# A change to a kernel

A Trainium2 kernel in Tile for eight cores. Each change is traced through the code before it is run; then its result is given, and at the end why.

## The inputs

From the reference program:

~~~python
kernel_name = 'mk_cond_seq_d1_seqx_r2_88543b'
~~~

The reference program's inputs, by name, type and shape, before any split over the cores:

~~~text
x: bfloat16 [4, 1024, 512]
cond_1024: bfloat16 [4, 512]
L0_cond_ln_g: bfloat16 [512]
L0_cond_ln_b: bfloat16 [512]
L0_cond_Wg: bfloat16 [512, 512]
L0_cond_bg: bfloat16 [512]
L0_cond_Wb: bfloat16 [512, 512]
L0_cond_bb: bfloat16 [512]
L0_cond_Wqkv: bfloat16 [1536, 512]
L0_cond_bqkv: bfloat16 [1536]
L0_cond_Wp: bfloat16 [512, 512]
L0_cond_bp: bfloat16 [512]
L0_cond_W1: bfloat16 [2048, 512]
L0_cond_b1: bfloat16 [2048]
L0_cond_W2: bfloat16 [512, 2048]
L0_cond_b2: bfloat16 [512]
~~~

## The kernel

This version passes the check below.

~~~python
import concourse.bass as bass
import concourse.tile as tile
from concourse import mybir
from concourse.libnrt import (
    PhysicalAddress,
    get_dma_mask_from_physical,
    logical_to_physical_core_id,
)
from concourse.masks import make_identity
BF = mybir.dt.bfloat16
F32 = mybir.dt.float32
ACTF = mybir.ActivationFunctionType
ALU = mybir.AluOpType
POOL = mybir.EngineType.Pool
SP = mybir.EngineType.SP
PE = mybir.EngineType.PE
ACT = mybir.EngineType.Activation
DVE = mybir.EngineType.DVE
EPS = 1e-5
SHIFT = 56.0
LOW, HIGH = 1e-36, 1e32
SECTIONS = [(0, 3, g) for g in range(3)] + [(t, 1, 3) for t in range(3)] + [(3, 1, g) for g in range(4)]
INV = 1.0 / 512.0 ** 0.5
def input_shard_spec():
    return {
        "x": (("core_a", "core_b"), "hbm", None),
        "cond_1024": (("core_a", "core_b"), None),
    }
def _peer(arm, rank):
    lg = arm.logical - arm.logical % 8 + rank
    phys = logical_to_physical_core_id(lg, arm.node_id_4)
    pa = PhysicalAddress.from_phys(phys, node_id=arm.node_id_4)
    mask = get_dma_mask_from_physical(arm.pa.phys, phys)
    return pa.pnc, pa.rid, mask
def kernel(tc, ins, outs):
    nc = tc.nc
    with (
        tc.sbuf_pool(name="const", bufs=1) as cp,
        tc.sbuf_pool(name="pbuf", bufs=8) as pp,
        tc.sbuf_pool(name="work", bufs=2) as wp,
        tc.psum_pool(name="ps_s", bufs=1) as ps_s,
        tc.psum_pool(name="ps_o", bufs=1) as ps_o,
        tc.psum_pool(name="ps_m", bufs=1) as ps_m,
    ):
        k = _Kernel()
        k.tc, k.nc, k.ins, k.out = tc, nc, ins, outs[0]
        k.cp, k.pp, k.wp, k.ps_s, k.ps_o, k.ps_m = cp, pp, wp, ps_s, ps_o, ps_m
        k.KV = [[cp.tile([128, 512 + 4 * 132], BF, name=f"kv{s}{g}") for g in range(4)] for s in range(2)]
        k.rx = [cp.tile([128, 7, 512], BF, name=f"rx{t}") for t in range(3)]
        k.rx3 = [cp.tile([128, 7, 256], BF, name=f"rx3{t}") for t in range(2)]
        k.flags = cp.tile([128, 8, 1], F32, name="flags")
        k.rxf = nc.dram_tensor("rxf", [7, 128, 4, 512], BF)
        k.yf = cp.tile([128, 4, 512], BF, name="yf")
        k.y = [cp.tile([128, 512], BF, name=f"y{t}") for t in range(3)]
        k.y3 = [cp.tile([128, 256], BF, name=f"y3{t}") for t in range(2)]
        with tc.collective(
            replica_groups=[list(range(8))],
            shared_outs=[t[:] for t in k.KV[1] + k.rx + k.rx3 + [k.flags]] + [k.rxf[:, :, :, :]],
            sems=11,
        ) as cc:
            k.cc = cc
            with tc.manual_schedule(engines={PE, ACT, DVE, POOL}):
                k.held, k.used = set(), [0, 1]
                k.head()
                k.main()
                k.guard()
class _Kernel:
    def W(self, n):
        return self.ins["L0_cond_" + n]
    def head(self):
        tc, nc, cp, wp = self.tc, self.nc, self.cp, self.wp
        W = self.W
        x, cond = self.ins["x"], self.ins["cond_1024"]
        wg = cp.tile([128, 4, 512], BF, name="wg")
        wb = cp.tile([128, 4, 512], BF, name="wb")
        wp_n = self.wp_n = cp.tile([128, 4, 512], BF, name="wp_n")
        wq_n = self.wq_n = cp.tile([128, 4, 3, 512], BF, name="wq_n")
        xs = self.xs = cp.tile([128, 4, 512], BF, name="xs")
        condb = cp.tile([128, 512], BF, name="condb")
        vecs = cp.tile([4, 4 * 128 + 384], BF, name="vecs")
        bpb = self.bpb = cp.tile([128, 512], BF, name="bpb")
        xr = x[0, :, :].rearrange("(t p) d -> p t d", p=128)
        wqr = W("Wqkv")[:, :].rearrange("(t p c) d -> p t c d", t=4, c=3)
        nat = lambda n: W(n)[:, :].rearrange("(t p) d -> p t d", p=128)
        v4 = lambda n: W(n)[:].rearrange("(t p) -> t p", t=4)
        epst = cp.tile([128, 1], F32, name="epst")
        nc.vector.memset(epst[:], EPS)
        warm = cp.tile([128, 1], F32, name="warm")
        nc.scalar.activation(warm[:], epst[:], ACTF.Exp)
        nc.scalar.dma_start(out=condb[:], in_=cond[0:1, :].partition_broadcast(128))
        for i, n in enumerate(("ln_g", "bg", "ln_b", "bb")):
            nc.scalar.dma_start(out=vecs[:, i * 128:(i + 1) * 128], in_=v4(n))
        for t0, t1 in ((0, 1), (1, 2), (2, 4)):
            nc.sync.dma_start(out=xs[:, t0:t1, :], in_=xr[:, t0:t1, :])
        nc.sync.dma_start(out=wg[:], in_=nat("Wg"))
        nc.sync.dma_start(out=wq_n[:, 0, 0:2, :], in_=wqr[:, 0, 0:2, :])
        nc.sync.dma_start(out=vecs[:, 512:896], in_=v4("bqkv"))
        nc.sync.dma_start(out=wb[:], in_=nat("Wb"))
        nc.sync.dma_start(out=wq_n[:, 0, 2, :], in_=wqr[:, 0, 2, :])
        for g in range(1, 4):
            nc.sync.dma_start(out=wq_n[:, g, :, :], in_=wqr[:, g, :, :])
        nc.sync.dma_start(out=wp_n[:], in_=nat("Wp"))
        nc.sync.dma_start(out=bpb[:], in_=W("bp")[:].rearrange("(o d) -> o d", o=1).partition_broadcast(128))
        zer = self.zer = cp.tile([128, 512], BF, name="zer")
        nc.vector.memset(zer[:], 0.0)
        ident = self.ident = cp.tile([128, 128], BF, name="ident")
        make_identity(nc, ident[:])
        ident4 = ident[0:4, 0:4]
        ones1 = self.ones1 = cp.tile([1, 128], BF, name="ones1")
        nc.vector.memset(ones1[:], 1.0)
        for g in range(4):
            vv = self.KV[0][g][:, 512:].rearrange("p (t h e) -> p t h e", t=4, h=4)
            nc.vector.memset(vv[:, :, :, 32:33], 1.0)
        nhalf = self.nhalf = cp.tile([128, 4], F32, name="nhalf")
        nc.vector.memset(nhalf[:], -0.5)
        wT = self.wT = [[cp.tile([128, 4, 128], BF, name=f"wT{g}{c}") for c in range(3)] for g in range(4)]
        hT = self.hT = [cp.tile([128, 512], BF, name=f"hT{k}") for k in range(4)]
        self.qT = [cp.tile([128, 512], BF, name=f"qT{g}") for g in range(4)]
        self.qb = [cp.tile([128, 1], F32, name=f"qb{g}") for g in range(4)]
        self.vb = [cp.tile([128, 1], F32, name=f"vb{g}") for g in range(4)]
        gam = cp.tile([128, 4], F32, name="gam")
        ga = cp.tile([128, 4], F32, name="ga")
        ba = self.ba = cp.tile([128, 4], F32, name="ba")
        A = self.A = cp.tile([128, 4], F32, name="A")
        C = self.C = cp.tile([128, 4], F32, name="C")
        Cb = self.Cb = cp.tile([128, 4], BF, name="Cb")
        mv = cp.tile([128, 4, 2], F32, name="mv")
        ve = cp.tile([128, 4], F32, name="ve")
        rstd = cp.tile([128, 4], F32, name="rstd")
        xh = [cp.tile([128, 512], BF, name=f"xh{t}") for t in range(4)]
        gm = self.gm = [cp.tile([128, 512], BF, name=f"gm{t}") for t in range(4)]
        nmr = cp.tile([128, 2], F32, name="nmr")
        vT = cp.tile([128, 28], F32, name="vT")
        lng, bg, lnb, bb = (vT[:, i * 4:(i + 1) * 4] for i in range(4))
        self.bq, self.bv = vT[:, 16:20], vT[:, 24:28]
        def accum(src, dst):
            jk = wp.tile([128, 512], BF, name="jk", tag="jk")
            nc.scalar.activation(jk[:], src, ACTF.Copy, accum_out=dst)
        st = [wp.tile([128, 6], F32, name=f"st{t}") for t in range(4)]
        for p in (0, 2):
            for t in (p, p + 1):
                nc.vector.bn_stats(out=st[t][:], in_=xs[:, t, :])
            if p:
                nc.vector.scalar_tensor_tensor(out=nmr[:], in0=mv[:, 0:2, 0], scalar=-1.0, in1=rstd[:, 0:2],
                                               op0=ALU.mult, op1=ALU.mult)
            for t in (p, p + 1):
                nc.vector.bn_aggr(out=mv[:, t, :], in_=st[t][:])
            nc.vector.tensor_scalar(out=ve[:, p:p + 2], in0=mv[:, p:p + 2, 1], scalar1=EPS, scalar2=None, op0=ALU.add)
            nc.gpsimd.tensor_tensor(out=rstd[:, p:p + 2], in0=ve[:, p:p + 2], in1=nhalf[:, 0:2], op=ALU.pow)
        def dot(src, dst):
            jv = wp.tile([128, 512], BF, name="jv", tag="jv")
            nc.vector.scalar_tensor_tensor(out=jv[:], in0=src, scalar=1.0, in1=condb[:],
                                           op0=ALU.mult, op1=ALU.mult, accum_out=dst)
        for t in (0, 1):
            nc.scalar.activation(xh[t][:], xs[:, t, :], ACTF.Identity, scale=rstd[:, t:t + 1], bias=nmr[:, t:t + 1])
        for t in (1, 2):
            nc.vector.tensor_mul(out=gm[t][:], in0=wg[:, t, :], in1=condb[:])
            accum(gm[t][:], ga[:, t:t + 1])
        dot(wg[:, 3, :], ga[:, 3:4])
        for t in (2, 3):
            nc.vector.tensor_scalar(out=xh[t][:], in0=xs[:, t, :], scalar1=mv[:, t, 0:1],
                                    scalar2=rstd[:, t:t + 1], op0=ALU.subtract, op1=ALU.mult)
        dot(wg[:, 0, :], ga[:, 0:1])
        self.busy(14)
        th = [self.ps_s.tile([128, 3 - i, 1024], BF, name=f"th{i}", tag=f"s{3 - i}") for i in range(2)]
        vps = self.ps_o.tile([128, 512], BF, name="vps", tag="o")
        bq3 = vecs[:, 512:896].rearrange("t (p c) -> t p c", c=3)
        def xT(t):
            for k in range(4):
                nc.tensor.transpose(th[k % 2][:, k // 2, t * 128:(t + 1) * 128],
                                    xh[t][:, k * 128:(k + 1) * 128], ident[:])
        xT(0)
        xT(1)
        tw, _ = self.mtile([128, 2, 4, 128], BF)
        for c in (0, 1):
            for k in range(4):
                nc.tensor.transpose(tw[:, c, k, :], wq_n[:, 0, c, k * 128:(k + 1) * 128], ident[:])
        for i in range(4):
            nc.tensor.transpose(vps[:, i * 4:(i + 1) * 4], vecs[:, i * 128:(i + 1) * 128], ident4)
        for c in range(3):
            nc.tensor.transpose(vps[:, 16 + c * 4:20 + c * 4], bq3[:, :, c], ident4)
        xT(2)
        xT(3)
        nc.vector.tensor_copy(out=vT[:], in_=vps[:, 0:28])
        for c in (0, 1):
            nc.scalar.activation(wT[0][c][:], tw[:, c, :, :], ACTF.Copy)
        nc.vector.tensor_add(out=gam[:], in0=ga[:], in1=bg)
        nc.vector.tensor_mul(out=A[:], in0=gam[:], in1=lng)
        qw, _ = self.mtile([128, 512], F32)
        for k in range(4):
            nc.tensor.matmul(qw[:], lhsT=wT[0][0][:, k, :], rhs=wb[:, k, :], start=(k == 0), stop=(k == 3))
        hsrc = lambda k: th[k % 2][:, k // 2, 0:512]
        for k in (0, 2, 3):
            nc.vector.tensor_scalar(out=hT[k][:], in0=hsrc(k), scalar1=A[:, k:k + 1], scalar2=None, op0=ALU.mult)
        nc.scalar.activation(hT[1][:], hsrc(1), ACTF.Copy, scale=A[:, 1:2])
        for t in range(4):
            nc.gpsimd.tensor_mul(out=gm[t][:], in0=wb[:, t, :], in1=condb[:])
        pj = [self.ps_s.tile([128, 3 - i, 512], F32, name=f"pj{i}", tag=f"s{3 - i}")[:, 0, :] for i in range(2)]
        for k in (0, 1, 2, 3):
            nc.tensor.matmul(pj[0], lhsT=wT[0][1][:, k, :], rhs=hT[k][:], start=(k == 0), stop=(k == 3))
        for k in (0, 1, 2, 3):
            nc.tensor.matmul(pj[1], lhsT=wT[0][0][:, k, :], rhs=hT[k][:], start=(k == 0), stop=(k == 3))
        t1 = self.t1 = cp.tile([128, 4], F32, name="t1")
        t1b = cp.tile([128, 4], BF, name="t1b")
        qd = cp.tile([128, 1], F32, name="qd")
        jq = wp.tile([128, 512], BF, name="jv", tag="jv")
        nc.vector.tensor_mul(out=t1[:], in0=gam[:], in1=lnb)
        nc.vector.tensor_add(out=t1[:], in0=t1[:], in1=bb)
        nc.vector.tensor_copy(out=t1b[:], in_=t1[:])
        nc.vector.scalar_tensor_tensor(out=jq[:], in0=qw[:], scalar=1.0, in1=condb[:],
                                       op0=ALU.mult, op1=ALU.mult, accum_out=qd[:])
        nc.vector.tensor_add(out=qd[:], in0=qd[:], in1=self.bq[:, 0:1])
        qv = self.mtile([128, 512], F32)[0]
        for k in range(4):
            nc.tensor.matmul(qv[:, 0:1], lhsT=wT[0][0][:, k, :], rhs=t1b[:, k:k + 1], start=(k == 0), stop=(k == 3))
        tv = self.ps_o.tile([128, 4, 128], BF, name="tv", tag="o")
        for k in range(4):
            nc.tensor.transpose(tv[:, k, :], wq_n[:, 0, 2, k * 128:(k + 1) * 128], ident[:])
        nc.vector.tensor_add(out=self.qb[0][:], in0=qv[:, 0:1], in1=qd[:])
        nc.scalar.activation(self.KV[0][0][:, 0:512], pj[0], ACTF.Copy)
        nc.scalar.activation(wT[0][2][:], tv[:], ACTF.Copy)
        nc.vector.tensor_scalar(out=self.qT[0][:, 0:256], in0=pj[1][:, 0:256], scalar1=self.qb[0][:], scalar2=None,
                                op0=ALU.add)
        nc.scalar.activation(self.qT[0][:, 256:512], pj[1][:, 256:512], ACTF.Identity, bias=self.qb[0][:])
        self.v0 = self.proj_pieces(0, 2)
        for f in self.v0[:2]:
            f()
    def beta(self):
        nc, cp = self.nc, self.cp
        A, C = self.A, self.C
        for t in range(4):
            jv = self.wp.tile([128, 512], BF, name="jv", tag="jv")
            nc.vector.tensor_scalar(out=jv[:], in0=self.gm[t][:], scalar1=1.0, scalar2=0.0, op0=ALU.mult, op1=ALU.add,
                                    accum_out=self.ba[:, t:t + 1])
        nc.vector.tensor_add(out=self.Cb[:], in0=self.ba[:], in1=self.t1[:])
        nc.vector.tensor_add(out=C[:], in0=self.ba[:], in1=self.t1[:])
        scr = nc.dram_tensor("ac_scr", [2, 512], F32)
        self.Abc = cp.tile([128, 512], F32, name="Abc")
        self.Cbc = cp.tile([128, 512], F32, name="Cbc")
        for i, (v, dst) in enumerate(((A, self.Abc), (C, self.Cbc))):
            nc.sync.dma_start(out=scr[i, :].rearrange("(k p) -> p k", p=128), in_=v[:])
            nc.sync.dma_start(out=dst[:], in_=scr[i:i + 1, :].partition_broadcast(128))
    def mtile(self, shape, dtype, hold=False):
        b = min((b for b in range(2) if b not in self.held), key=lambda b: self.used[b])
        if hold:
            self.held.add(b)
        self.touch(b)
        return self.ps_m.tile(shape, dtype, name=f"m{b}", tag=f"m{b}"), b
    def touch(self, b):
        self.used[b] = max(self.used) + 1
    def busy(self, n):
        for _ in range(n):
            w, _ = self.mtile([128, 512], F32)
            self.nc.tensor.matmul(w[:], lhsT=self.zer[:, 0:128], rhs=self.zer[:], start=True, stop=True,
                                  skip_group_check=True)
    def bias_mm(self, g, b, which=(0, 2)):
        nc = self.nc
        for i in which:
            for k in range(4):
                nc.tensor.matmul(b[:, i:i + 1], lhsT=self.wT[g][i][:, k, :], rhs=self.Cb[:, k:k + 1],
                                 start=(i == which[0] and k == 0), stop=(k == 3), skip_group_check=True)
        if 0 in which:
            nc.vector.tensor_add(out=self.qb[g][:], in0=b[:, 0:1], in1=self.bq[:, g:g + 1])
        if 2 in which:
            nc.vector.tensor_scalar(out=self.vb[g][:], in0=b[:, 2:3], scalar1=self.bv[:, g:g + 1], scalar2=INV,
                                    op0=ALU.add, op1=ALU.mult)
    def send_kv(self, g):
        cc = self.cc
        for arm in self.tc.SwitchCoreId([POOL]):
            pid, rid, mask = _peer(arm, (arm.logical % 8) ^ 1)
            cc.remote_dma(self.KV[1][g][:], self.KV[0][g][:], remote_sem=cc.sems[g], pid=pid, routing_id=rid,
                          dma_engine_mask=mask)
        cc.wait_inc(cc.sems[g], 16, acquire=[self.KV[1][g][:]])
    def wT_piece(self, g, c):
        nc = self.nc
        m, _ = self.mtile([128, 4, 128], BF)
        for k in range(4):
            nc.tensor.transpose(m[:, k, :], self.wq_n[:, g, c, k * 128:(k + 1) * 128], self.ident[:])
        nc.vector.tensor_copy(out=self.wT[g][c][:], in_=m[:])
    def wpT_piece(self, c):
        nc = self.nc
        m, _ = self.mtile([128, 512], BF)
        for d in range(4):
            nc.tensor.transpose(m[:, d * 128:(d + 1) * 128], self.wp_n[:, d, c * 128:(c + 1) * 128], self.ident[:])
        nc.vector.tensor_copy(out=self.wpT[:, c, :], in_=m[:])
    def bias_piece(self, g, which=(0, 2)):
        self.bias_mm(g, self.mtile([128, 256], F32)[0], which)
    def proj_pieces(self, g, c):
        nc, st = self.nc, {}
        def piece(j):
            if j == 0:
                st["m"], st["b"] = self.mtile([128, 512], F32, hold=True)
            m = st["m"]
            self.touch(st["b"])
            if j == 3:
                self.held.remove(st["b"])
            if c < 2:
                nc.tensor.matmul(m[:], lhsT=self.wT[g][c][:, j, :], rhs=self.hT[j][:], start=(j == 0), stop=(j == 3))
            else:
                for k in range(4):
                    nc.tensor.matmul(m[:, j * 128:(j + 1) * 128], lhsT=self.hT[k][:, j * 128:(j + 1) * 128],
                                     rhs=self.wT[g][2][:, k, :], start=(j == 0 and k == 0), stop=(k == 3),
                                     skip_group_check=True)
            if j == 3:
                if c == 0:
                    nc.vector.tensor_scalar(out=self.qT[g][:], in0=m[:], scalar1=self.qb[g][:],
                                            scalar2=None, op0=ALU.add)
                elif c == 1:
                    nc.vector.tensor_copy(out=self.KV[0][g][:, 0:512], in_=m[:])
                else:
                    vv = self.KV[0][g][:, 512:].rearrange("p (t h e) -> p t h e", t=4, h=4)
                    nc.vector.tensor_copy(out=vv[:, :, :, 0:32], in_=m[:].rearrange("p (t h e) -> p t h e", t=4, h=4))
                    self.send_kv(g)
        return [lambda j=j: piece(j) for j in range(4)]
    def oT_piece(self, g):
        nc = self.nc
        m, _ = self.mtile([128, 512], BF)
        for t in range(3):
            nc.tensor.transpose(m[:, t * 128:(t + 1) * 128], self.o_sb[:, t, g * 128:(g + 1) * 128], self.ident[:])
        nc.vector.tensor_scalar(out=self.oT[g][:], in0=m[:, 0:384], scalar1=INV, scalar2=self.vb[g][:],
                                op0=ALU.mult, op1=ALU.add)
    def out_pieces(self, t):
        nc, wp, st = self.nc, self.wp, {}
        h1 = lambda: st["h1"][:]
        def mm(c):
            if c == 0:
                st["m"], st["b"] = self.mtile([128, 512], F32, hold=True)
            self.touch(st["b"])
            if c == 3:
                self.held.remove(st["b"])
            nc.tensor.matmul(st["m"][:], lhsT=self.oTs(t, c), rhs=self.wpT[:, c, :],
                             start=(c == 0), stop=(c == 3))
            if c == 3:
                st["h1"] = wp.tile([128, 512], F32, name="h1", tag="h1")
                nc.vector.tensor_add(out=h1(), in0=st["m"][:], in1=self.xb[:, t, :])
        def stats():
            nm = ("st2", 6), ("mv2", 2), ("r2", 1), ("u", 512), ("hc", 512)
            for name, w in nm:
                st[name] = wp.tile([128, w], F32, name=name, tag=name)
            nc.vector.bn_stats(out=st["st2"][:], in_=h1())
            nc.vector.bn_aggr(out=st["mv2"][:], in_=st["st2"][:])
            nc.vector.tensor_scalar(out=st["r2"][:], in0=st["mv2"][:, 1:2], scalar1=EPS, scalar2=None, op0=ALU.add)
            nc.gpsimd.tensor_tensor(out=st["r2"][:], in0=st["r2"][:], in1=self.nhalf[:, 0:1], op=ALU.pow)
            nc.gpsimd.tensor_add(out=st["hc"][:], in0=h1(), in1=self.Cbc[:])
        def scale():
            nc.vector.scalar_tensor_tensor(out=st["u"][:], in0=h1(), scalar=st["mv2"][:, 0:1], in1=self.Abc[:],
                                           op0=ALU.subtract, op1=ALU.mult)
        def last():
            nc.vector.scalar_tensor_tensor(out=self.y[t][:], in0=st["u"][:], scalar=st["r2"][:], in1=st["hc"][:],
                                           op0=ALU.mult, op1=ALU.add)
            nc.sync.dma_start(out=self.out[0, t * 128:(t + 1) * 128, :], in_=self.y[t][:])
            self.to_rank0([(self.rx[t], self.y[t], self.cc.sems[4 + t], t, slice(0, 512))])
        return [lambda c=c: mm(c) for c in range(4)] + [stats, scale, last]
    def to_rank0(self, parts):
        nc, cc = self.nc, self.cc
        ov = self.out[:, :, :].rearrange("b (s t p) d -> p (b s) t d", s=2, t=4)
        for arm in self.tc.SwitchCoreId([POOL, SP]):
            r = arm.logical % 8
            if r:
                pid, rid, mask = _peer(arm, 0)
                for rx, y, sem, t, cols in parts:
                    cc.remote_dma(rx[:, r - 1, :], y[:], remote_sem=sem, pid=pid, routing_id=rid, dma_engine_mask=mask)
            else:
                total = sum(_peer(arm, k)[2].bit_count() for k in range(1, 8))
                for rx, y, sem, t, cols in parts:
                    cc.wait_inc(sem, total, acquire=[rx[:]])
                    nc.sync.dma_start(out=ov[:, 1:8, t, cols], in_=rx[:])
    def slots(self):
        fills = []
        for sec, (q0, nq, g) in enumerate(SECTIONS):
            cells = [(s, kt, q) for s in (0, 1) for kt in range(4) for q in range(nq)]
            for i in range(0, len(cells), 4):
                runs = []
                for s, kt, q in cells[i:i + 4]:
                    if runs and runs[-1][:2] == [s, kt]:
                        runs[-1][3] += 1
                    else:
                        runs.append([s, kt, q, 1])
                fills += [(sec, g, h, runs) for h in range(4)]
        res = []
        while fills:
            n = 3 - len(res) % 2
            res.append(fills[:n])
            fills = fills[n:]
        return res
    def qk(self, i, sl):
        nc = self.nc
        nb = 3 - i % 2
        s = self.ps_s.tile([128, nb, 512], F32, name="s", tag=f"s{nb}")
        for b, (sec, g, h, runs) in enumerate(sl):
            c0 = 0
            for src, kt, q, n in runs:
                qc = (SECTIONS[sec][0] + q) * 128
                nc.tensor.matmul(
                    s[:, b, c0:c0 + n * 128],
                    lhsT=self.KV[src][g][32 * h:32 * h + 32, kt * 128:(kt + 1) * 128],
                    rhs=self.qT[g][32 * h:32 * h + 32, qc:qc + n * 128],
                    start=True, stop=True, tile_position=(32 * h, 0), skip_group_check=True)
                c0 += n * 128
        p = self.pp.tile([128, 3, 512], BF, name="p", tag="p")
        n = len(sl)
        nc.scalar.activation(p[:, 0:n, :], s[:, 0:n, :], ACTF.Exp, bias=-SHIFT)
        return [(f, p, b) for b, f in enumerate(sl)]
    def pv(self, f, p, b):
        nc = self.nc
        sec, g, h, runs = f
        cells = 32 * SECTIONS[sec][1]
        if sec not in self.left:
            self.left[sec] = cells
            self.o = self.ps_o.tile([128, 512], F32, name="o", tag="o")
        j = 0
        for src, kt, q, n in runs:
            vv = self.KV[src][g][:, 512:].rearrange("p (t h e) -> p t h e", t=4, h=4)[:, kt, h, :]
            for qq in range(q, q + n):
                c0 = qq * 132 + h * 33
                nc.tensor.matmul(self.o[:, c0:c0 + 33], lhsT=p[:, b, j * 128:(j + 1) * 128], rhs=vv,
                                 start=(self.left[sec] == cells), stop=(self.left[sec] == 1),
                                 skip_group_check=True)
                self.left[sec] -= 1
                j += 1
        if self.left[sec] == 0:
            self.normalize(*SECTIONS[sec])
            return True
        return False
    def normalize(self, q0, nq, g):
        nc, wp = self.nc, self.wp
        oc = wp.tile([128, 3, 4, 33], F32, name="oc", tag="oc")
        rc = self.rc[:, q0:q0 + nq, g, :, :]
        osb = self.o_sb[:, q0:q0 + nq, g * 128:(g + 1) * 128].rearrange("p q (h e) -> p q h e", h=4)
        ov = self.o[:, 0:nq * 132].rearrange("p (q h e) -> p q h e", q=nq, h=4)
        if nq > 1:
            nc.vector.tensor_copy(out=oc[:, 0:nq], in_=ov)
            nc.vector.reciprocal(out=rc, in_=oc[:, 0:nq, :, 32:33])
            nc.gpsimd.tensor_mul(out=osb, in0=oc[:, 0:nq, :, 0:32], in1=rc.to_broadcast([128, nq, 4, 32]))
        else:
            nc.vector.reciprocal(out=rc, in_=ov[:, :, :, 32:33])
            nc.vector.tensor_mul(out=osb, in0=ov[:, :, :, 0:32], in1=rc.to_broadcast([128, nq, 4, 32]))
    def main(self):
        nc, cp = self.nc, self.cp
        self.left = {}
        self.o_sb = cp.tile([128, 4, 512], BF, name="o_sb")
        self.oT = [cp.tile([128, 384], BF, name=f"oT{g}") for g in range(3)]
        self.oT1 = {(t, g): cp.tile([128, 128], BF, name=f"oT{t}{g}")
                    for t, g in [(0, 3), (1, 3), (2, 3), (3, 0), (3, 1), (3, 2), (3, 3)]}
        self.rc = cp.tile([128, 4, 4, 4, 1], F32, name="rc")
        self.wpT = cp.tile([128, 4, 512], BF, name="wpT")
        self.xb = cp.tile([128, 3, 512], F32, name="xb")
        slots = self.slots()
        n = len(slots)
        chain, single = [], []
        put = lambda i, f: single.append((i, f))
        run = []
        chain += [(0, f) for f in self.v0[2:]]
        run += [self.beta]
        run += [lambda c=c: self.wT_piece(1, c) for c in (1, 0, 2)]
        run += [lambda: self.bias_piece(0, (2,)), lambda: self.bias_piece(1)]
        nv = len(run)
        for g in (1, 2, 3):
            for c in (1, 0, 2):
                a = self.proj_pieces(g, c)
                if c == 1 and g > 1:
                    a.insert(1, lambda g=g: self.bias_piece(g))
                if g < 3:
                    a.insert(-2, lambda g=g, c=c: self.wT_piece(g + 1, c))
                else:
                    a.insert(-2, lambda c=c: self.wpT_piece(c))
                run += a
        for i, f in enumerate(run):
            chain.append((1 if i < nv else 2 + (i - nv) * 26 // (len(run) - nv), f))
        chain.append((29, lambda: self.wpT_piece(3)))
        for i in (28, 30, 31, 32, 33, 34, 37, 40, 41, 44, 45, 46):
            put(i + 0.9, lambda: self.busy(1))
        for g, i in enumerate((13, 22, 32)):
            put(i, lambda g=g: self.oT_piece(g))
        def xb(t):
            nc.gpsimd.tensor_add(out=self.xb[:, t, :], in0=self.xs[:, t, :], in1=self.bpb[:])
        for t in range(3):
            put(16 + 3 * t, lambda t=t: xb(t))
        put(30, self.tail_rows)
        for t, i in enumerate((34, 37, 41)):
            put(i, lambda t=t: self.tr1(t, 3))
            pc = self.out_pieces(t)
            chain += [(i + 1 + j // 2, pc[j]) for j in range(4)]
            for j in range(3):
                put(i + 2.5 + j, pc[4 + j])
        put(45, lambda: self.tr1(3, 0))
        put(47, lambda: self.tr1(3, 1))
        b = self.base_pieces()
        for j, i in zip((0, 1, 2, 4, 5, 6, 7, 3, 8), (45, 46, 46, 48, 48, 49, 49, 50, 50)):
            chain.append((i, b[j]))
        single.sort(key=lambda e: e[0])
        queue, hold = [], None
        for i in range(n):
            new = self.qk(i, slots[i])
            if hold is not None and i > hold[1]:
                hold = None
            while queue and queue[0][3] <= i - 2:
                f, p, b, _ = queue[0]
                if hold is not None and f[0] != hold[0]:
                    break
                queue.pop(0)
                if self.pv(f, p, b):
                    hold = f[0], i + (SECTIONS[f[0]][1] == 1)
            queue += [(f, p, b, i) for f, p, b in new]
            while True:
                c, d = (bool(q) and q[0][0] <= i for q in (chain, single))
                if not c and not d:
                    break
                (single if d and (self.held or not c) else chain).pop(0)[1]()
        for _, fn in sorted(chain + single, key=lambda e: e[0]):
            fn()
        self.tail(queue)
    def tail_rows(self):
        nc, cp = self.nc, self.cp
        r = cp.tile([1, 512], F32, name="bc_r")
        self.bc_hi = cp.tile([1, 512], BF, name="bc_hi")
        self.bc_lo = cp.tile([1, 512], BF, name="bc_lo")
        nc.vector.tensor_add(out=r[:], in0=self.Cbc[0:1, :], in1=self.bpb[0:1, :])
        nc.vector.tensor_copy(out=self.bc_hi[:], in_=r[:])
        nc.vector.tensor_sub(out=self.bc_lo[:], in0=r[:], in1=self.bc_hi[:])
    def base_pieces(self):
        nc = self.nc
        self.h = {}
        def mm(j, lhsT, rhs):
            first = j not in self.h
            if first:
                self.h[j], _ = self.mtile([128, 512], F32, hold=True)
            nc.tensor.matmul(self.h[j][:], lhsT=lhsT[:], rhs=rhs, start=first, stop=False)
        res = []
        for j in range(2):
            res.append(lambda j=j: mm(j, self.ident, self.xs[:, 3, :]))
            if j == 0:
                res.append(lambda: mm(0, self.ones1, self.bpb[0:1, :]))
            else:
                res.append(lambda: mm(1, self.ones1, self.bc_hi[:]))
                res.append(lambda: mm(1, self.ones1, self.bc_lo[:]))
            for g in range(2):
                res.append(lambda j=j, g=g: mm(j, self.oT1[3, g], self.wpT[:, g, :]))
        return res
    def oTs(self, t, g):
        return self.oT[g][:, t * 128:(t + 1) * 128] if t < 3 and g < 3 else self.oT1[t, g][:]
    def tr1(self, t, g, tag=None):
        nc = self.nc
        m = self.ps_s.tile([128, 128], BF, name="t3", tag=tag) if tag else self.mtile([128, 128], BF)[0]
        nc.tensor.transpose(m[:], self.o_sb[:, t, g * 128:(g + 1) * 128], self.ident[:])
        nc.vector.tensor_scalar(out=self.oTs(t, g), in0=m[:], scalar1=INV, scalar2=self.vb[g][:],
                                op0=ALU.mult, op1=ALU.add)
    def tail(self, queue):
        nc, wp = self.nc, self.wp
        last = queue[-1][3]
        free = f"s{2 + last % 2}"
        while queue and queue[0][3] < last:
            f, p, b, _ = queue.pop(0)
            self.pv(f, p, b)
        def pr(g):
            for j in range(2):
                nc.tensor.matmul(self.h[j][:], lhsT=self.oTs(3, g), rhs=self.wpT[:, g, :], start=False, stop=(g == 3))
        self.tr1(3, 2, free)
        while queue:
            f, p, b, _ = queue.pop(0)
            self.pv(f, p, b)
        pr(2)
        self.tr1(3, 3, free)
        pr(3)
        self.flag()
        ha, hb = self.h[0], self.h[1]
        halves = [slice(0, 256), slice(256, 512)]
        st = wp.tile([128, 6], F32, name="st3")
        mv2 = wp.tile([128, 2], F32, name="mv3")
        r2 = wp.tile([128, 1], F32, name="r3")
        u = wp.tile([128, 512], F32, name="u3")
        nc.vector.bn_stats(out=st[:], in_=ha[:])
        nc.vector.bn_aggr(out=mv2[:], in_=st[:])
        nc.vector.tensor_scalar(out=r2[:], in0=mv2[:, 1:2], scalar1=EPS, scalar2=None, op0=ALU.add)
        nc.gpsimd.tensor_tensor(out=r2[:], in0=r2[:], in1=self.nhalf[:, 0:1], op=ALU.pow)
        inc = self.cc.remote_dma_broadcast_einops(self.flags[:], self.mine[:], remote_sem=self.cc.sems[9],
                                                  repeat="R p f -> S p R f")
        nc.vector.scalar_tensor_tensor(out=u[:], in0=ha[:], scalar=mv2[:, 0:1], in1=self.Abc[:],
                                       op0=ALU.subtract, op1=ALU.mult)
        for j, cs in enumerate(halves):
            nc.vector.scalar_tensor_tensor(out=self.y3[j][:], in0=u[:, cs], scalar=r2[:], in1=hb[:, cs],
                                           op0=ALU.mult, op1=ALU.add)
            nc.sync.dma_start(out=self.out[0, 384:512, cs], in_=self.y3[j][:])
        self.to_rank0([(self.rx3[j], self.y3[j], self.cc.sems[7 + j], 3, halves[j]) for j in range(2)])
        self.cc.wait_inc(self.cc.sems[9], inc, acquire=[self.flags[:]])
    def flag(self):
        nc, cp = self.nc, self.cp
        rc = self.rc[:, :, :, :, :].rearrange("p a b c o -> p (a b c o)")
        cl = cp.tile([128, 64], F32, name="cl")
        ne = cp.tile([128, 64], F32, name="ne")
        self.mine = cp.tile([128, 1], F32, name="mine")
        nc.vector.tensor_scalar(out=cl[:], in0=rc, scalar1=LOW, scalar2=HIGH, op0=ALU.max, op1=ALU.min)
        nc.vector.scalar_tensor_tensor(out=ne[:], in0=rc, scalar=1.0, in1=cl[:], op0=ALU.mult, op1=ALU.not_equal,
                                       accum_out=self.mine[:])
    def guard(self):
        tc, nc, cp = self.tc, self.nc, self.cp
        tot = cp.tile([128, 1], BF, name="tot")
        one = cp.tile([128, 1], BF, name="one")
        bad = cp.tile([1, 1], mybir.dt.int32, name="bad")
        nc.vector.memset(one[:], 1.0)
        with nc.allow_low_precision("only zero or not matters"):
            nc.vector.reduce_sum(out=tot[:], in_=self.flags[:, :, 0], axis=mybir.AxisListType.X)
        m = self.ps_o.tile([1, 1], F32, name="cnt", tag="o")
        nc.tensor.matmul(m[:], lhsT=tot[:], rhs=one[:], start=True, stop=True)
        nc.vector.tensor_copy(out=bad[:], in_=m[:])
        rv = nc.values_load(bad[:], engines=[PE, ACT, DVE, POOL, SP])
        with tc.If(rv > 0, preferred_fallthrough_block=False):
            self.fallback()
    def fallback(self):
        nc, wp = self.nc, self.wp
        for t in range(4):
            for g in range(4):
                for h in range(4):
                    self.exact_head(t, g, h)
                m = self.ps_m.tile([128, 128], BF, name="m0", tag="m0")
                nc.tensor.transpose(m[:], self.o_sb[:, t, g * 128:(g + 1) * 128], self.ident[:])
                nc.vector.tensor_scalar(out=self.oTs(t, g), in0=m[:], scalar1=INV, scalar2=self.vb[g][:],
                                        op0=ALU.mult, op1=ALU.add)
            m = self.ps_m.tile([128, 512], F32, name="m1", tag="m1")
            for g in range(4):
                nc.tensor.matmul(m[:], lhsT=self.oTs(t, g), rhs=self.wpT[:, g, :], start=(g == 0), stop=(g == 3))
            h1 = wp.tile([128, 512], F32, name="h1", tag="h1")
            hc = wp.tile([128, 512], F32, name="hc", tag="hc")
            u = wp.tile([128, 512], F32, name="u", tag="u")
            st = wp.tile([128, 6], F32, name="st2", tag="st2")
            mv = wp.tile([128, 2], F32, name="mv2", tag="mv2")
            r2 = wp.tile([128, 1], F32, name="r2", tag="r2")
            nc.vector.tensor_add(out=h1[:], in0=self.xs[:, t, :], in1=self.bpb[:])
            nc.vector.tensor_add(out=h1[:], in0=m[:], in1=h1[:])
            nc.vector.bn_stats(out=st[:], in_=h1[:])
            nc.vector.bn_aggr(out=mv[:], in_=st[:])
            nc.vector.tensor_scalar(out=r2[:], in0=mv[:, 1:2], scalar1=EPS, scalar2=None, op0=ALU.add)
            nc.gpsimd.tensor_tensor(out=r2[:], in0=r2[:], in1=self.nhalf[:, 0:1], op=ALU.pow)
            nc.vector.tensor_add(out=hc[:], in0=h1[:], in1=self.Cbc[:])
            nc.vector.scalar_tensor_tensor(out=u[:], in0=h1[:], scalar=mv[:, 0:1], in1=self.Abc[:],
                                           op0=ALU.subtract, op1=ALU.mult)
            nc.vector.scalar_tensor_tensor(out=self.yf[:, t, :], in0=u[:], scalar=r2[:], in1=hc[:],
                                           op0=ALU.mult, op1=ALU.add)
            nc.sync.dma_start(out=self.out[0, t * 128:(t + 1) * 128, :], in_=self.yf[:, t, :])
        ov = self.out[:, :, :].rearrange("b (s t p) d -> p (b s) t d", s=2, t=4)
        sem, cc = self.cc.sems[10], self.cc
        for arm in self.tc.SwitchCoreId([POOL, SP]):
            r = arm.logical % 8
            if r:
                pid, rid, mask = _peer(arm, 0)
                cc.remote_dma(self.rxf[r - 1, :, :, :], self.yf[:], remote_sem=sem, pid=pid, routing_id=rid,
                              dma_engine_mask=mask)
            else:
                total = sum(_peer(arm, k)[2].bit_count() for k in range(1, 8))
                cc.wait_inc(sem, total, acquire=[self.rxf[:, :, :, :]])
                for t in range(4):
                    nc.sync.dma_start(out=ov[:, 1:8, t, :], in_=self.rxf[:, :, t, :].rearrange("r p d -> p r d"))
    def exact_head(self, t, g, h):
        nc, wp = self.nc, self.wp
        hs = slice(32 * h, 32 * h + 32)
        s = self.ps_s.tile([128, 2, 512], F32, name="sx", tag="s3")
        for src in range(2):
            nc.tensor.matmul(s[:, src, :], lhsT=self.qT[g][hs, t * 128:(t + 1) * 128], rhs=self.KV[src][g][hs, 0:512],
                             start=True, stop=True, tile_position=(32 * h, 0))
        mx = wp.tile([128, 1], F32, name="mx", tag="mx")
        nc.vector.reduce_max(out=mx[:], in_=s[:], axis=mybir.AxisListType.XY)
        nc.vector.tensor_scalar(out=mx[:], in0=mx[:], scalar1=-1.0, scalar2=None, op0=ALU.mult)
        p = self.pp.tile([128, 3, 512], BF, name="p", tag="p")
        nc.scalar.activation(p[:, 0:2, :], s[:], ACTF.Exp, bias=mx[:])
        pt = self.ps_s.tile([128, 8, 128], BF, name="pt", tag="s2")
        for j in range(8):
            nc.tensor.transpose(pt[:, j, :], p[:, j // 4, (j % 4) * 128:(j % 4 + 1) * 128], self.ident[:])
        pT = self.pp.tile([128, 3, 512], BF, name="p", tag="p")
        nc.vector.tensor_copy(out=pT[:, 0:2, :], in_=pt[:].rearrange("p (a b) c -> p a (b c)", a=2))
        o = self.ps_o.tile([128, 33], F32, name="ox", tag="o")
        for j in range(8):
            vv = self.KV[j // 4][g][:, 512:].rearrange("p (t h e) -> p t h e", t=4, h=4)[:, j % 4, h, :]
            nc.tensor.matmul(o[:], lhsT=pT[:, j // 4, (j % 4) * 128:(j % 4 + 1) * 128], rhs=vv,
                             start=(j == 0), stop=(j == 7))
        rl = wp.tile([128, 1], F32, name="rl", tag="rl")
        nc.vector.reciprocal(out=rl[:], in_=o[:, 32:33])
        c0 = g * 128 + h * 32
        nc.vector.tensor_scalar(out=self.o_sb[:, t, c0:c0 + 32], in0=o[:, 0:32], scalar1=rl[:], scalar2=None,
                                op0=ALU.mult)
~~~

## The check

Each version is built for the chip and then run in the instruction-level simulator with its race detector on. The run must end, and the outputs must be finite and agree with the reference within bounds. A version can fail by a data race, a semaphore race, a deadlock, NaN or inf, wrong values, a read of memory that it has not written, or a refusal by the build. The simulator fills memory that was never written with NaN and refuses most reads of bytes that still belong to an earlier tile. Tile gives a tile its slot at its first write; tiles of one tag take their slots in the order in which the code first writes them, while other ready work may be reordered; a deadlock over slots is found when the kernel is built. The race detector takes semaphore waits and drains, with what follows from them, as order. Queue order serves between TensorE's matmuls and transposes, except in the row-tile case below; on another engine it does not order a compute instruction's write after an earlier compute instruction's read, whatever the distance. It also counts as data races, when nothing orders them, two engines on one PSUM bank and 32-partition quadrant, reads included; two matmuls from different row tiles of one tiling mode into one bank and quadrant; and two Pool instructions in which different Q7 cores both read or both write the same 16 partitions, the cores being counted from each operand's start partition. A wait on an engine's compute instruction covers its earlier compute instructions. Most reads of SBUF or PSUM bytes last written under another tensor's name are refused, padding included.

## Change 1, to the kernel above

~~~diff
--- before.py
+++ after.py
@@ -87,9 +87,10 @@
         nc.vector.memset(epst[:], EPS)
         warm = cp.tile([128, 1], F32, name="warm")
         nc.scalar.activation(warm[:], epst[:], ACTF.Exp)
-        nc.scalar.dma_start(out=condb[:], in_=cond[0:1, :].partition_broadcast(128))
         for i, n in enumerate(("ln_g", "bg", "ln_b", "bb")):
             nc.scalar.dma_start(out=vecs[:, i * 128:(i + 1) * 128], in_=v4(n))
+            if i == 0:
+                nc.scalar.dma_start(out=condb[:], in_=cond[0:1, :].partition_broadcast(128))
         for t0, t1 in ((0, 1), (1, 2), (2, 4)):
             nc.sync.dma_start(out=xs[:, t0:t1, :], in_=xr[:, t0:t1, :])
         nc.sync.dma_start(out=wg[:], in_=nat("Wg"))
@@ -151,77 +152,82 @@
             jv = wp.tile([128, 512], BF, name="jv", tag="jv")
             nc.vector.scalar_tensor_tensor(out=jv[:], in0=src, scalar=1.0, in1=condb[:],
                                            op0=ALU.mult, op1=ALU.mult, accum_out=dst)
+        vps = self.ps_o.tile([128, 512], BF, name="vps", tag="o")
+        bq3 = vecs[:, 512:896].rearrange("t (p c) -> t p c", c=3)
+        self.busy(14)
+        for i in range(4):
+            nc.tensor.transpose(vps[:, i * 4:(i + 1) * 4], vecs[:, i * 128:(i + 1) * 128], ident4)
         for t in (0, 1):
             nc.scalar.activation(xh[t][:], xs[:, t, :], ACTF.Identity, scale=rstd[:, t:t + 1], bias=nmr[:, t:t + 1])
         for t in (1, 2):
             nc.vector.tensor_mul(out=gm[t][:], in0=wg[:, t, :], in1=condb[:])
             accum(gm[t][:], ga[:, t:t + 1])
-        dot(wg[:, 3, :], ga[:, 3:4])
+        nc.vector.tensor_copy(out=vT[:, 0:16], in_=vps[:, 0:16])
         for t in (2, 3):
             nc.vector.tensor_scalar(out=xh[t][:], in0=xs[:, t, :], scalar1=mv[:, t, 0:1],
                                     scalar2=rstd[:, t:t + 1], op0=ALU.subtract, op1=ALU.mult)
+        dot(wg[:, 3, :], ga[:, 3:4])
         dot(wg[:, 0, :], ga[:, 0:1])
-        self.busy(14)
         th = [self.ps_s.tile([128, 3 - i, 1024], BF, name=f"th{i}", tag=f"s{3 - i}") for i in range(2)]
-        vps = self.ps_o.tile([128, 512], BF, name="vps", tag="o")
-        bq3 = vecs[:, 512:896].rearrange("t (p c) -> t p c", c=3)
+        hps = [th[0][:, 0, :], th[1][:, 0, :], th[0][:, 1, :], th[0][:, 2, :]]
         def xT(t):
             for k in range(4):
-                nc.tensor.transpose(th[k % 2][:, k // 2, t * 128:(t + 1) * 128],
-                                    xh[t][:, k * 128:(k + 1) * 128], ident[:])
+                nc.tensor.transpose(hps[k][:, t * 128:(t + 1) * 128], xh[t][:, k * 128:(k + 1) * 128], ident[:])
         xT(0)
-        xT(1)
         tw, _ = self.mtile([128, 2, 4, 128], BF)
         for c in (0, 1):
             for k in range(4):
                 nc.tensor.transpose(tw[:, c, k, :], wq_n[:, 0, c, k * 128:(k + 1) * 128], ident[:])
-        for i in range(4):
-            nc.tensor.transpose(vps[:, i * 4:(i + 1) * 4], vecs[:, i * 128:(i + 1) * 128], ident4)
+        xT(1)
+        xT(2)
+        xT(3)
         for c in range(3):
             nc.tensor.transpose(vps[:, 16 + c * 4:20 + c * 4], bq3[:, :, c], ident4)
-        xT(2)
-        xT(3)
-        nc.vector.tensor_copy(out=vT[:], in_=vps[:, 0:28])
         for c in (0, 1):
             nc.scalar.activation(wT[0][c][:], tw[:, c, :, :], ACTF.Copy)
+        nc.scalar.activation(vT[:, 16:28], vps[:, 16:28], ACTF.Copy)
         nc.vector.tensor_add(out=gam[:], in0=ga[:], in1=bg)
         nc.vector.tensor_mul(out=A[:], in0=gam[:], in1=lng)
+        t1 = self.t1 = cp.tile([128, 4], F32, name="t1")
+        t1b = cp.tile([128, 4], BF, name="t1b")
+        qd = cp.tile([128, 1], F32, name="qd")
+        nc.gpsimd.tensor_mul(out=t1[:], in0=gam[:], in1=lnb)
+        nc.gpsimd.tensor_add(out=t1[:], in0=t1[:], in1=bb)
+        nc.gpsimd.tensor_copy(out=t1b[:], in_=t1[:])
         qw, _ = self.mtile([128, 512], F32)
         for k in range(4):
             nc.tensor.matmul(qw[:], lhsT=wT[0][0][:, k, :], rhs=wb[:, k, :], start=(k == 0), stop=(k == 3))
-        hsrc = lambda k: th[k % 2][:, k // 2, 0:512]
+        tv = self.ps_o.tile([128, 4, 128], BF, name="tv", tag="o")
+        for k in range(4):
+            nc.tensor.transpose(tv[:, k, :], wq_n[:, 0, 2, k * 128:(k + 1) * 128], ident[:])
         for k in (0, 2, 3):
-            nc.vector.tensor_scalar(out=hT[k][:], in0=hsrc(k), scalar1=A[:, k:k + 1], scalar2=None, op0=ALU.mult)
-        nc.scalar.activation(hT[1][:], hsrc(1), ACTF.Copy, scale=A[:, 1:2])
+            nc.vector.tensor_scalar(out=hT[k][:], in0=hps[k][:, 0:512], scalar1=A[:, k:k + 1], scalar2=None,
+                                    op0=ALU.mult)
+        nc.scalar.activation(hT[1][:], hps[1][:, 0:512], ACTF.Copy, scale=A[:, 1:2])
+        nc.scalar.activation(wT[0][2][:], tv[:], ACTF.Copy)
         for t in range(4):
             nc.gpsimd.tensor_mul(out=gm[t][:], in0=wb[:, t, :], in1=condb[:])
-        pj = [self.ps_s.tile([128, 3 - i, 512], F32, name=f"pj{i}", tag=f"s{3 - i}")[:, 0, :] for i in range(2)]
+        pk = self.ps_s.tile([128, 3, 512], F32, name="pk", tag="s3")[:, 0, :]
         for k in (0, 1, 2, 3):
-            nc.tensor.matmul(pj[0], lhsT=wT[0][1][:, k, :], rhs=hT[k][:], start=(k == 0), stop=(k == 3))
-        for k in (0, 1, 2, 3):
-            nc.tensor.matmul(pj[1], lhsT=wT[0][0][:, k, :], rhs=hT[k][:], start=(k == 0), stop=(k == 3))
-        t1 = self.t1 = cp.tile([128, 4], F32, name="t1")
-        t1b = cp.tile([128, 4], BF, name="t1b")
-        qd = cp.tile([128, 1], F32, name="qd")
+            nc.tensor.matmul(pk, lhsT=wT[0][1][:, k, :], rhs=hT[k][:], start=(k == 0), stop=(k == 3))
         jq = wp.tile([128, 512], BF, name="jv", tag="jv")
-        nc.vector.tensor_mul(out=t1[:], in0=gam[:], in1=lnb)
-        nc.vector.tensor_add(out=t1[:], in0=t1[:], in1=bb)
-        nc.vector.tensor_copy(out=t1b[:], in_=t1[:])
         nc.vector.scalar_tensor_tensor(out=jq[:], in0=qw[:], scalar=1.0, in1=condb[:],
                                        op0=ALU.mult, op1=ALU.mult, accum_out=qd[:])
         nc.vector.tensor_add(out=qd[:], in0=qd[:], in1=self.bq[:, 0:1])
+        pq = self.ps_s.tile([128, 2, 512], F32, name="pq", tag="s2")[:, 0, :]
         qv = self.mtile([128, 512], F32)[0]
         for k in range(4):
-            nc.tensor.matmul(qv[:, 0:1], lhsT=wT[0][0][:, k, :], rhs=t1b[:, k:k + 1], start=(k == 0), stop=(k == 3))
-        tv = self.ps_o.tile([128, 4, 128], BF, name="tv", tag="o")
+            nc.tensor.matmul(qv[:, 256:257], lhsT=wT[0][0][:, k, :], rhs=t1b[:, k:k + 1], start=(k == 0), stop=(k == 3))
         for k in range(4):
-            nc.tensor.transpose(tv[:, k, :], wq_n[:, 0, 2, k * 128:(k + 1) * 128], ident[:])
-        nc.vector.tensor_add(out=self.qb[0][:], in0=qv[:, 0:1], in1=qd[:])
-        nc.scalar.activation(self.KV[0][0][:, 0:512], pj[0], ACTF.Copy)
-        nc.scalar.activation(wT[0][2][:], tv[:], ACTF.Copy)
-        nc.vector.tensor_scalar(out=self.qT[0][:, 0:256], in0=pj[1][:, 0:256], scalar1=self.qb[0][:], scalar2=None,
+            nc.tensor.matmul(pq[:, 0:256], lhsT=wT[0][0][:, k, :], rhs=hT[k][:, 0:256], start=(k == 0), stop=(k == 3))
+        nc.vector.tensor_add(out=self.qb[0][:], in0=qv[:, 256:257], in1=qd[:])
+        pr = self.mtile([128, 256], F32)[0]
+        for k in range(4):
+            nc.tensor.matmul(pr[:], lhsT=wT[0][0][:, k, :], rhs=hT[k][:, 256:512], start=(k == 0), stop=(k == 3))
+        nc.scalar.activation(self.KV[0][0][:, 0:512], pk, ACTF.Copy)
+        nc.vector.tensor_scalar(out=self.qT[0][:, 0:256], in0=pq[:, 0:256], scalar1=self.qb[0][:], scalar2=None,
                                 op0=ALU.add)
-        nc.scalar.activation(self.qT[0][:, 256:512], pj[1][:, 256:512], ACTF.Identity, bias=self.qb[0][:])
+        nc.scalar.activation(self.qT[0][:, 256:512], pr[:], ACTF.Identity, bias=self.qb[0][:])
         self.v0 = self.proj_pieces(0, 2)
         for f in self.v0[:2]:
             f()
@@ -449,24 +455,24 @@
         n = len(slots)
         chain, single = [], []
         put = lambda i, f: single.append((i, f))
-        run = []
         chain += [(0, f) for f in self.v0[2:]]
-        run += [self.beta]
-        run += [lambda c=c: self.wT_piece(1, c) for c in (1, 0, 2)]
-        run += [lambda: self.bias_piece(0, (2,)), lambda: self.bias_piece(1)]
-        nv = len(run)
-        for g in (1, 2, 3):
+        chain.append((1, lambda: self.wT_piece(1, 1)))
+        for g, i0, i1 in ((1, 2, 10), (2, 10, 19), (3, 19, 28)):
+            run = []
             for c in (1, 0, 2):
                 a = self.proj_pieces(g, c)
                 if c == 1 and g > 1:
                     a.insert(1, lambda g=g: self.bias_piece(g))
+                if g == 1 and c == 1:
+                    a.insert(2, lambda: self.wT_piece(1, 0))
+                    a += [self.beta, lambda: self.wT_piece(1, 2), lambda: self.bias_piece(0, (2,)),
+                          lambda: self.bias_piece(1)]
                 if g < 3:
-                    a.insert(-2, lambda g=g, c=c: self.wT_piece(g + 1, c))
+                    a.insert(-2 if g > 1 or c != 1 else 3, lambda g=g, c=c: self.wT_piece(g + 1, c))
                 else:
                     a.insert(-2, lambda c=c: self.wpT_piece(c))
                 run += a
-        for i, f in enumerate(run):
-            chain.append((1 if i < nv else 2 + (i - nv) * 26 // (len(run) - nv), f))
+            chain += [(i0 + j * (i1 - i0) // len(run), f) for j, f in enumerate(run)]
         chain.append((29, lambda: self.wpT_piece(3)))
         for i in (28, 30, 31, 32, 33, 34, 37, 40, 41, 44, 45, 46):
             put(i + 0.9, lambda: self.busy(1))
~~~

### Trace

1. The hunks, in the diff's order.
 - DMA hunk: the `condb` load moves behind the first `vecs` load on the scalar queue.
 - Head: `vps` (tag `o`), `busy(14)` and the four vector transposes move up. `vT[:, 0:16]` is copied on DVE and `vT[:, 16:28]` on ACT, and `dot(wg[:, 3, :])` moves.
 - `hps` remaps the four h transposes over `th` (tags `s3`, `s2`). `xT(1)` to `xT(3)` follow the `tw` transposes.
 - `t1` and `t1b` move to Pool. `tv` and `wT[0][2]` come earlier.
 - `pj` becomes `pk` (`s3`), `pq` (`s2`, columns 0:256) and `pr` (an `mtile`). `qv` uses column 256.
 - Main: the chain for g = 1, 2, 3 is placed by ranges 2–10, 10–19 and 19–28, with `beta`, the wT pieces and the bias pieces inserted in g = 1.

2. The `condb` move. Its readers (`tensor_mul` into `gm`, `dot`, the `jq` product, the Pool multiplies) come later in the code and `condb` has one writer, so a tracked dependency covers them. This closes.

3. Names used early. `busy` reads `zer`, and the transposes read `ident4`; both are set above. `self.held, self.used` are set before `head()`. The sources `vecs[:, 0:512]` are loaded by the scalar DMAs. All are written before use.

4. `vps` and its bank. Could DVE's read of columns 0:16 and ACT's read of 16:28 meet in one bank? PE writes 0:16, DVE runs `tensor_copy(out=vT[:, 0:16], ...)`, PE then writes `vps[:, 16 + c * 4:20 + c * 4]`, and ACT reads 16:28. The PE write to the same bank of the same tile comes after the DVE read, and dependencies are kept per bank within a tensor, so it waits for that read. ACT's read then waits for the PE write. The two reads are ordered through PE.

 Each transpose writes four bf16 at unit step from an even column, so every pair is an aligned word, as the Trainium skill's PSUM page demands for 2-byte transposes. ACT and DVE may read bf16 in PSUM, and the output is fp32 in SBUF.

5. Can the in-order queues now form a cycle?
 - PE: busy, vps 0:16, xT(0), tw, xT(1..3), bq3, qw, tv, pk, qv, pq, pr, v0.
 - DVE: gm1, gm2, vT copy, xh2, xh3, dots, gam, A, hT0/2/3, jq, qd, qb, qT.
 - ACT: xh0, xh1, accums, wT00, wT01, vT copy, hT1, wT02, KV, qT.
 - Pool: rstd, t1, t1b, gm.

 DVE's vT copy needs only vps 0:16, which precedes xT(0) on PE. xT(2) needs xh2, behind that copy. bq3 needs the copy. ACT's wT needs tw and its own accums, which need gm1 and gm2. qw needs wT00. `tv` needs both vps readers; ACT's copy stands before hT1 and waits only for bq3. pk needs hT: hT1 waits for A and th, and A waits for `ga` and vT. Every edge points backward; no cycle.

6. Tag `o` has one buffer. `vps` is followed by `tv`, whose reader is `wT[0][2]` on ACT, and later by `o` in `pv`. Each first write comes after the previous tile's readers in code.

7. `th` layout. `hps` is th0 bank 0, th1 bank 0, th0 bank 1, th0 bank 2; a row of 1024 bf16 is 2048 bytes, one bank, and th0 has three. `xT(t)` writes columns t*128 for t = 0..3, so 0:512 is fully written and the reads take `hps[k][:, 0:512]`. hT0, hT2 and hT3 (DVE) read th0, hT1 (ACT) reads th1: separate banks. `pk` takes `s3` after th0's readers and `pq` takes `s2` after hT1. No fault here.

8. The `mtile` rotation. `used = [0, 1]`; fourteen busy calls alternate and end on bank 1. tw gets m0 (2*4*128*2 = 2048 bytes), qw m1, qv m0, pr m1, v0 m0 (held).
 - qv waits for tw's ACT readers, which precede.
 - pr waits for jq on DVE. jq needs qw and nothing later on PE; the `qb` add behind it needs qv, which PE issues before pr.
 - v0 waits for the `qb` add.

 Is qv read where written? The matmuls write `qv[:, 256:257]` with start at k = 0, and `qb` reads the same column. pr is [128, 256] and is filled whole before ACT reads it.

9. Projection result. `pq[:, 0:256]` and `pr` come from hT columns 0:256 and 256:512 and feed the two halves of `qT[0]`. DVE and ACT now read different banks. `pk` is written across 512 columns before the KV copy. The next `s` tiles of both tags wait for these readers.

10. Pool operands. `gam`, `lnb`, `bb`, `t1` and `t1b` are all SBUF, which is legal as Pool may not touch PSUM. Could t1 go stale between Pool instructions? All operands start at partition 0, so each Q7 core reads only its own writes, and the chain is tracked as read-after-write. `vT[:, 8:16]` comes from DVE's copy; ACT's write to 16:28 is disjoint. `qd` reads `bq` (16:20) after ACT's write. The later Pool write of gm1 and gm2 waits for the ACT accums. This closes.

11. g = 1 chain by hand. c = 1 starts [p0, p1, p2, p3]; `insert(2, W10)`, append beta, W12, b0, b1, then `insert(3, W21)` gives [p0, p1, W10, W21, p2, p3, beta, W12, b0, b1]. c = 0 is [p0, p1, W20, p2, p3] and c = 2 is [p0, p1, W22, p2, p3]; 20 items.
 - wT[1][1] is written by the item at index 1, before p0.
 - b1 needs W10, W12 and `Cb` from beta: all earlier. b0 needs wT[0][2] from the head.
 - c = 0's p3 reads `qb[1]`, set by b1.
 - During the hold, W10 and W21 both fall on the other bank; W21 waits for W10's DVE copy, already issued.

 The projection accumulates in its own bank, so a transpose elsewhere does not clear its bits.

12. Is anything read by `qk` before its write? `qk(i)` runs ahead of the chain items of index i.
 - Section 1 starts at fill 24, in slot 9 (slots 0–8 take 23). K[1] ends at j = 5, index 4; qT[1] at j = 14, index 2 + 112//20 = 7. V's p2 and p3 are j = 18, 19, index 9, after `qk(9)`. But `qk` reads only columns 0:512, and no `pv` of slot 9 runs before i = 11.
 - Cells of src = 1 begin at fill 36, slot 14, after `send_kv(1)` at 9.
 - Section 2 starts at fill 48, slot 19. The g = 2 run has 16 items; the last is 10 + 135//16 = 18.
 - Section 3 starts at fill 72, slot 28. The last g = 3 item is 19 + 135//16 = 27.

 Every `qk` follows its writes.

13. g = 2 and g = 3 inputs. W21, W20 and W22 are written in g = 1, and bias(2) at position 1 of g = 2 needs W20 and W22, already done. The W3 pieces come in g = 2. `oT_piece(0)` at 13 needs `vb[0]`, set at index 2 + 64//20 = 5. `Cbc` is loaded by beta at index 4 and used first by `tail_rows` at 30. `chain` stays in ascending index order, so the head of the list never blocks.

14. Semaphores: `send_kv` still runs once per g in the order 0, 1, 2, 3, and no increment or wait is altered.

15. Weighing. No fault has been found. The riskiest new access is the split read of the `vps` bank by DVE and ACT, closed by the PE write `vps[:, 16 + c * 4:20 + c * 4]` between them; next is V[1] finishing after `qk(9)`, closed by `queue[0][3] <= i - 2`. The forecast is a pass.

Verdict before the run: it passes the check (chance of passing: 90 in 100).

### Result

The version passed the check.

## Why change 1 passed

A near version read memory that it had not written, or went out of bounds:

~~~text
concourse.bass_interp.WorkerFailure: Worker process crashed during simulation: 1 (exit code 1), 2 (exit code 1), 3 (exit code 1), 5 (exit code 1), 6 (exit code 1)
Worker 1 raised RuntimeError: Attempt to read data for sbuf tensor qT1_199 (id: 57) accessed memory that's uninitialized
(The other workers' errors are in this exception's `raised`, and on stderr.)
~~~

From that version to this one:

~~~diff
--- before.py
+++ after.py
@@ -456,9 +456,8 @@
         chain, single = [], []
         put = lambda i, f: single.append((i, f))
-        run = []
         chain += [(0, f) for f in self.v0[2:]]
-        run += [lambda: self.wT_piece(1, 1)]
-        nv = 1
-        for g in (1, 2, 3):
+        chain.append((1, lambda: self.wT_piece(1, 1)))
+        for g, i0, i1 in ((1, 2, 10), (2, 10, 19), (3, 19, 28)):
+            run = []
             for c in (1, 0, 2):
                 a = self.proj_pieces(g, c)
@@ -474,6 +473,5 @@
                     a.insert(-2, lambda c=c: self.wpT_piece(c))
                 run += a
-        for i, f in enumerate(run):
-            chain.append((1 if i < nv else 2 + (i - nv) * 26 // (len(run) - nv), f))
+            chain += [(i0 + j * (i1 - i0) // len(run), f) for j, f in enumerate(run)]
         chain.append((29, lambda: self.wpT_piece(3)))
         for i in (28, 30, 31, 32, 33, 34, 37, 40, 41, 44, 45, 46):
~~~

The place most easily broken is the first score matmul of section 1, which reads `self.qT[g]` for g = 1. Section 0 has 24 fills and slots 0 to 8 hold 23, so `qk(9)` already takes fill 24, and it runs before the chain items of index 9.

The g = 1 run has 20 items; the write of `qT[1]` is j = 14. In the passing version `(i0 + j * (i1 - i0) // len(run), f)` with range 2 to 10 gives 2 + 112//20 = 7.

In the near version one spread covered all 52 items after `nv = 1`: 2 + 14 * 26 // 52 = 9, after `qk(9)`. The message names `qT1_199` as uninitialized. It does not name the instruction. In the code only `qk` and the fallback's `exact_head` read `qT[1]`, and of these only `qk(9)` is traced before the write.

Tile takes dependencies from the accesses in the order in which the code traces them, so a read traced before the write gets no dependency on it; the message shows that the simulator refuses unwritten bytes.

In the kernel before the change the g = 1 run had only the three `wT_piece(2, c)` pieces inserted, 15 items in all: 47 items followed `nv`, `qT[1]` was j = 9, and 2 + 234//47 = 6 kept it early.

On a chip. No chip run of this version is shown, and a pass in the simulator leaves that open.

The trace in hindsight. The forecast was right. Step 12 decided it: it put section 1 in slot 9 and `qT[1]` at index 7, and its other counts recount (K[1] at 4, V[1] at 9, last g = 2 item at 18, last g = 3 item at 27).



Step 15 ranked the `vps` bank first, while the near run shows that the schedule of `qT[1]` was the narrower margin; step 12 had closed it. The result settles, for the simulator only, the PE ordering in step 4; the absence of a slot cycle was settled already when the kernel was built.

To carry over. When pieces are added to or moved within a software schedule whose position is computed from list length, recompute the index of every producer and compare it with the first consumer slot, remembering whether the consumer is issued before the pieces of the same index.
